# A change to a kernel

A Trainium2 kernel in raw Bass. Each change is traced through the code before it is run; then its result is given, and at the end why.

## The inputs

From the reference program:

~~~python
kernel_name = 'mk_xattn_ffn_d4_seqx_r8_e5c9c8'
~~~

The reference program's inputs, by name, type and shape:

~~~text
x: float32 [8, 128, 256]
ctx_1024: float32 [8, 128, 128]
fside_BxSx2_0: float32 [8, 128, 2]
mask_BxS2_bf1: bool [8, 128]
L0_xattn_Wq: float32 [256, 256]
L0_xattn_Wkv: float32 [128, 512]
L0_xattn_Wout: float32 [256, 256]
L0_xattn_bout: float32 [256]
L0_ffn_w_router: float32 [256, 16]
L0_ffn_we1: float32 [16, 256, 128]
L0_ffn_we3: float32 [16, 256, 128]
L0_ffn_we2: float32 [16, 128, 256]
L0_ffn_ws1: float32 [256, 512]
L0_ffn_ws3: float32 [256, 512]
L0_ffn_ws2: float32 [512, 256]
L1_xattn_Wq: float32 [256, 2048]
L1_xattn_Wk: float32 [128, 1024]
L1_xattn_Wv: float32 [128, 1024]
L1_xattn_Wo: float32 [2048, 256]
L1_ffn_gate_w: float32 [1024, 256]
L1_ffn_up_w: float32 [1024, 256]
L1_ffn_down_w: float32 [256, 1024]
L2_xattn_Wq: float32 [256, 256]
L2_xattn_Wkv: float32 [128, 512]
L2_xattn_Wout: float32 [256, 256]
L2_xattn_bout: float32 [256]
L2_ffn_w_gate: float32 [1024, 256]
L2_ffn_w_up: float32 [1024, 256]
L2_ffn_w_down: float32 [256, 1024]
L3_xattn_Wq: float32 [256, 256]
L3_xattn_Wkv: float32 [128, 512]
L3_xattn_Wout: float32 [256, 256]
L3_xattn_bout: float32 [256]
L3_ffn_gate_w: float32 [16, 256]
L3_ffn_W1: float32 [16, 176, 256]
L3_ffn_W2: float32 [16, 256, 176]
L3_ffn_W3: float32 [16, 176, 256]
L3_ffn_Ws1: float32 [352, 256]
L3_ffn_Ws2: float32 [256, 352]
L3_ffn_Ws3: float32 [352, 256]
~~~

## The kernel

This version passes the check below. Parts that the changes do not touch are left out, as marked.

~~~python
from contextlib import ExitStack
import concourse.bass as bass
from concourse import mybir
F32 = mybir.dt.float32
F32R = mybir.dt.float32r
I32 = mybir.dt.int32
U8 = mybir.dt.uint8
ALU = mybir.AluOpType
ACT = mybir.ActivationFunctionType
AX_X = mybir.AxisListType.X
P = 128
B, S, D = 8, 128, 256
T = B * S
H = T // 2
KC = D // P
NT = H // P
HEADS, HD = 32, 8
GL = 4
E = 16
# ... lines 20 to 22 left out
RW = 2304
FW = 3 * D
LK = 2 * D + P
LQ = LK + P
LW = LQ + 2 * D
# ... lines 28 to 33 stand in the diff
FFN_CHUNKS = [20, 8, 8, 25]
FFN_ROUTED = [True, False, False, True]
# ... lines 36 to 43 left out
def build(nc, x_t, ctx_t, pos_rows, mask_row, mask_col, rope_w, rope_b, router_w, ffn_w0, ffn_w1,
          ffn_w2, ffn_w3, gqa_w, cols, ident_in, tri_in, out, n_phases=8):
    ffn_w = [ffn_w0, ffn_w1, ffn_w2, ffn_w3]
    PHASES = [("rope", 0), ("ffn", 0), ("gqa", 0), ("ffn", 1), ("rope", 1), ("ffn", 2), ("rope", 2),
              ("ffn", 3)][:n_phases]
    with ExitStack() as ctx:
        def sb(name, shape, dt=F32):
            return ctx.enter_context(nc.sbuf_tensor(name, shape, dt))
        def sem(name):
            return ctx.enter_context(nc.semaphore(name))
        def f32(ap):
            return ap.bitcast(F32)
        PS = ctx.enter_context(nc.psum_tensor("PS", [P, 8, 512], F32))
        cw_tab = {f: nc.dram_tensor(f"cw_tab{f}", [E, T], F32, kind="Internal").ap() for f in (0, 3)}
        turned = nc.dram_tensor("turned", [8, P, 2, H], F32, kind="Internal").ap()
        X = sb("X", [P, KC, T])
        h_hi_t = sb("h_hi_t", [P, KC, T], F32R)
        h_lo_t = sb("h_lo_t", [P, KC, T], F32R)
        h_tok = sb("h_tok", [P, 2 * NT, D])
        ctx_hi = sb("ctx_hi", [P, T], F32R)
        ctx_lo = sb("ctx_lo", [P, T], F32R)
        cos_t = sb("cos_t", [P, T])
# ... lines 66 to 72 stand in the diff
        wr_lo = sb("wr_lo", [P, 2, KC, E], F32R)
        st6 = sb("st6", [P, NT, 6])
        mv = sb("mv", [P, 2 * NT, 2])
        sd = sb("sd", [P, 2 * NT])
# ... lines 77 to 82 stand in the diff
        AR = sb("AR", [P, RSZ], F32R)
        AF = sb("AF", [P, FSZ])
# ... lines 85 to 93 left out
        k_msk = r(4 * 1024).rearrange("p (n g j t) -> p n g j t", n=4, g=2, j=4)
        rw_hi_t, rw_lo_t = r(RW), r(RW)
# ... lines 96 to 102 stand in the diff
        v9 = f(B * HEADS * 9 + 32)
        v_heads = v9[:, 0:B * HEADS * 9].rearrange("p (b h d) -> p b h d", b=B, h=HEADS)
        o_feat = f(2 * 512).rearrange("p (c n) -> p c n", c=2)
# ... lines 106 to 113 stand in the diff
        w_lo_t = r(2 * FW).rearrange("p (s n) -> p s n", s=2)
# ... lines 115 to 158 left out
        mbias = f(T).rearrange("p (b k) -> p b k", b=B)
        qw_in = f(2 * FW).rearrange("p (s n) -> p s n", s=2)
        qw_a = f(2 * FW).rearrange("p (s n) -> p s n", s=2)
# ... lines 162 to 168 stand in the diff
        ln_xT, ln_st, ln_mv, ln_sd, ln_rs, ln_h, ln_hT = (
# ... lines 170 to 176 stand in the diff
        rp_wr, k_in, q_in = ([sem(f"{n}{i}") for i in range(2)] for n in ("rp_wr", "k_in", "q_in"))
        k_one, km, lg_mm, at_mx, mt_mm, mt_ok, st_mm, at_exp, at_av = (
            sem(n) for n in ("k_one", "km", "lg_mm", "at_mx", "mt_mm", "mt_ok", "st_mm", "at_exp", "at_av"))
        o_ev, o_bk, o_rc, a_ok, at_z, a_hi, a_lo, op_mm = (
            sem(n) for n in ("o_ev", "o_bk", "o_rc", "a_ok", "at_z", "a_hi", "a_lo", "op_mm"))
        w13_in, w2_in = [sem("w13_in0"), sem("w13_in1")], [sem("w2_in0"), sem("w2_in1")]
        cw_in = [sem("cw_in0"), sem("cw_in1")]
        w13_hi, w13_lo, w2_hi, w2_lo = (sem(n) for n in ("w13_hi", "w13_lo", "w2_hi", "w2_lo"))
        ab, sil, gm, g_cw, g_q, g_hi, g_lo, o_mm = (
            sem(n) for n in ("ab", "sil", "gm", "g_cw", "g_q", "g_hi", "g_lo", "o_mm"))
        r_pr, r_ev = sem("r_pr"), sem("r_ev")
# ... lines 188 to 194 left out
        lw_in = [sem("lw_in0"), sem("lw_in1")]
        lw_hi, lw_lo, lo_hi, lo_lo = (sem(n) for n in ("lw_hi", "lw_lo", "lo_hi", "lo_lo"))
        l_ctx, lq_mm, lq_ev, lk_mm, lk_ev, lv_mm, lv_ev = (
            sem(n) for n in ("l_ctx", "lq_mm", "lq_ev", "lk_mm", "lk_ev", "lv_mm", "lv_ev"))
        l_lg, l_add, l_max, l_sub, l_exp, l_sum, l_rcp, l_nrm, l_T, l_pT, l_av, l_ohi, l_olo, l_out = (
            sem(n) for n in ("l_lg", "l_add", "l_max", "l_sub", "l_exp", "l_sum", "l_rcp", "l_nrm", "l_T",
                             "l_pT", "l_av", "l_ohi", "l_olo", "l_out"))
        l_mk = sem("l_mk")
        s_out = sem("s_out")
        block = ctx.enter_context(nc.Block())
        def half(u):
# ... lines 206 to 212 stand in the diff
            return n // 2 - (1 if n % 2 == 0 else 0), range(n - (2 - n % 2), n)
        def wait_from_1(eng, sem_, n):
            if n > 0:
                eng.wait_ge(sem_, n)
        def rot_place(t):
            return "kq"[t % 4 // 2], t // 4, t % 2
# ... lines 219 to 228 left out
        def chain(eng, sem_, done=0):
# ... lines 230 to 255 left out
        def product(pe, dst, sides, start=True, stop=True):
            for i, (wh, wl, mh, ml) in enumerate(sides):
                pe.matmul(dst, wh, mh, start=start and i == 0, stop=False)
                pe.matmul(dst, wh, ml, start=False, stop=False)
                last = pe.matmul(dst, wl, mh, start=False, stop=stop and i == len(sides) - 1)
# ... lines 261 to 279 stand in the diff
                    sp.dma_start(turned[t], f32(rot[:, t % 4])).then_inc(rp_wr[t % 2], 16)
                def read(t):
                    side, u, m = rot_place(t)
                    dst, arrived, parts = (K_all, k_in, (0, 0, 1)) if side == "k" else (f32(q_aug), q_in, (0, 1, 0))
                    sp.wait_ge(rp_wr[t % 2], 16 * (4 * a + t // 2 + 1))
                    for s, part in enumerate(parts):
                        sp.dma_start(dst[32 * s:32 * s + 32, GL * m:GL * m + GL, half(u)],
# ... lines 287 to 295 stand in the diff
                routed, rb = FFN_ROUTED[fi], ROUTED_BASE.get(fi)
                sp.wait_ge(x_out, 2 * p)
                def w_load(c, s, first):
                    src = ffn_w[fi][c] if isinstance(c, int) else \
                        ffn_w[fi][bass.ds(c, 1)].rearrange("a p n -> (a p) n")
                    if not first:
                        sp.wait_ge(w13_lo, CHUNK_BASE[fi] + c - 1)
                    sp.dma_start(w_raw[:, s, 0:2 * D], src[:, 0:2 * D]).then_inc(w13_in[s], 16)
                    if not first:
                        sp.wait_ge(w2_lo, CHUNK_BASE[fi] + c - 1)
                    sp.dma_start(w_raw[:, s, 2 * D:FW], src[:, 2 * D:FW]).then_inc(w2_in[s], 16)
# ... lines 307 to 365 left out
            for u in range(2):
                sp.wait_ge(x_out, 2 * (len(PHASES) - 1) + u + 1)
                sp.dma_start(out.rearrange("(k p) t -> p k t", p=P)[:, :, half(u)],
                             X[:, :, half(u)]).then_inc(s_out, 16)
            sp.wait_ge(s_out, 32)
        @block.gpsimd
# ... lines 372 to 377 stand in the diff
                def add(t):
                    pool.wait_ge(rp_mul, 8 * a + t + 1)
                    pool.tensor_tensor(rot_a[t % 4], rot_a[t % 4], rot_b[t % 4],
                                       ALU.add).then_inc(rp_add, 1)
                def rest(t):
                    pool.wait_ge(rp_hi, 8 * a + t + 1)
                    pool.tensor_tensor(rot[:, t % 4, 1, :], rot_a[t % 4], f32(rot[:, t % 4, 0, :]),
                                       ALU.subtract).then_inc(rp_klo, 1)
                def masked(w):
                    b, c, v = unit(w)
                    if w % UNITS in (0, UNITS // 2):
                        pool.wait_ge(k_in[b // 4], 96 * (a + 1))
                    if w % UNITS >= 4:
                        pool.wait_ge(st_mm, 2 * (w - 4) + 2)
                    shape = [96, 2, 4, S]
                    pool.tensor_tensor(k_msk[0:96, w % 4],
                                       K_all[0:96, GL * c + 2 * v:GL * c + 2 * v + 2, b * S:b * S + S]
# ... lines 395 to 406 stand in the diff
                def split(c, s, part, hi, lo):
                    pool.wait_ge(hi, cb + c + 1)
                    src = qw[:, c, part] if FFN_MX[fi] else w_raw[:, s, part]
                    pool.tensor_tensor(w_lo_t[:, s, part], src, f32(w_hi_t[:, s, part]),
                                       ALU.subtract).then_inc(lo, 1)
# ... lines 412 to 452 left out
            def gqa():
# ... lines 454 to 461 left out
                def norm(g):
                    for u in range(2):
                        pool.wait_ge(l_rcp, 2 * g + u + 1)
                        v = ls_t[:, u].rearrange("p b h k -> p (b h) k")
                        pool.tensor_tensor(v, v, l_rc[:, u, :].unsqueeze(2).to_broadcast([P, 8, S]),
                                           ALU.mult).then_inc(l_nrm, 1)
# ... lines 468 to 490 left out
            for p, (kind, i) in enumerate(PHASES):
                if kind == "rope":
                    rope(i, p)
                elif kind == "ffn":
# ... lines 495 to 497 left out
        @block.scalar
# ... lines 499 to 511 stand in the diff
                    act.wait_ge(ln_mv, n + 1)
                    act.activation(sd[:, NT * u:NT * u + NT], mv[:, NT * u:NT * u + NT, 1], ACT.Sqrt,
                                   bias=col[:, 6:7]).then_inc(ln_sd, 1)
                    if u == 0 and meanwhile:
                        meanwhile()
                if mx:
                    for u in range(2):
                        act.wait_ge(ln_hT, 2 * p + u + 1)
                        act.activation(h_q_t[u], PS[:, 4 + 2 * u:6 + 2 * u, :], ACT.Copy).then_inc(h_f32, 1)
                for u in range(2):
                    n = 2 * p + u
                    if mx:
                        act.wait_ge(h_q, u + 1)
                        src = h_q_t[u]
                    else:
                        act.wait_ge(ln_hT, n + 1)
                        src = PS[:, 4 + 2 * u:6 + 2 * u, :]
                    act.activation(h_hi_t[:, :, half(u)], src, ACT.Copy).then_inc(h_hi, 1)
# ... lines 530 to 539 stand in the diff
                    act.wait_ge(rp_add, 8 * a + t + 1)
                    if t >= 4:
                        act.wait_ge(rp_wr[t % 2], 16 * (4 * a + t // 2 - 1))
                    act.activation(rot[:, t % 4, 0, :], rot_a[t % 4], ACT.Copy).then_inc(rp_hi, 1)
                def root(u):
                    act.wait_ge(ln_mv, 2 * p + u + 1)
                    act.activation(sd[:, NT * u:NT * u + NT], mv[:, NT * u:NT * u + NT, 1], ACT.Sqrt,
                                   bias=col[:, 6:7]).then_inc(ln_sd, 1)
                def normed_hi(u):
# ... lines 549 to 565 stand in the diff
                    act.wait_ge(mt_mm, w + 1)
                    act.activation(q_aug[96:100, g:g + 2, b * S:b * S + S],
                                   PS[0:4, 7, 0:2 * P].rearrange("p (g t) -> p g t", g=2),
                                   ACT.Copy).then_inc(mt_ok, 1)
                def probs(w, g):
# ... lines 571 to 573 left out
                    act.activation(pT[:, w % 2, 4 * g:4 * g + 4].rearrange("p h t -> p (h t)"), PS[:, 2 + g, :],
                                   ACT.Exp, scale=HD ** -0.5).then_inc(at_exp, 1)
                def o_copy(n):
                    act.wait_ge(at_av, 2 * n + 2)
                    wait_from_1(act, o_bk, n - 1)
                    act.activation(o_feat[:, n % 2, :], PS[:, 4, :], ACT.Copy).then_inc(o_ev, 1)
                def attn_hi(n):
# ... lines 581 to 587 stand in the diff
                    if i % 2 == 0 and i >= 6:
# ... lines 589 to 592 left out
                        o_copy(n - 1)
# ... lines 594 to 602 stand in the diff
                routed, mx = FFN_ROUTED[fi], FFN_MX[fi]
# ... lines 604 to 646 left out
                if mx:
                    for c in range(n):
# ... lines 649 to 653 left out
                            w13_split(c + 1, (c + 1) % 2, 0, c == 0)
# ... lines 655 to 660 stand in the diff
                w13_split(1, 1, 0, True)
# ... lines 662 to 673 left out
                for c in range(1, peeled(fi)):
                    if routed and c == 2:
                        act.wait_ge(cw_turn, 1 if fi == 0 else 2)
                        act.activation(r_lgT[0:E, :], PS[0:E, 4:6, :].rearrange("p a b -> p (a b)"),
                                       ACT.Copy).then_inc(cw_row, 1)
                    chunk(c, c % 2, c // 2, c == 1, False)
                loop_end, tail = pairs(n)
                with act.Fori(peeled(fi) // 2, loop_end) as i:
# ... lines 682 to 687 stand in the diff
                act.wait_ge(x_out, 2 * p)
                def split_qk(g, s, i):
# ... lines 690 to 694 left out
                    act.activation(l_hi_t[:, s, 0:LK], l_raw[:, s, 0:LK], ACT.Copy).then_inc(lw_hi, 1)
# ... lines 696 to 748 left out
            for p, (kind, i) in enumerate(PHASES):
                if kind == "rope":
                    rope(i, p)
                elif kind == "ffn":
                    ffn(i, p)
                else:
# ... lines 755 to 765 stand in the diff
                            tr = pe.transpose(PS[:, 4 + 2 * u + t // 2, (t % 2) * D + k * P:(t % 2) * D + k * P + P],
                                              X[:, k, u * H + t * P:u * H + t * P + P], ident[:])
                    tr.then_inc(ln_xT, 1)
            def ln_back(p, halves=range(2)):
                for u in halves:
                    pe.wait_ge(ln_h, 2 * p + u + 1)
                    for t in range(NT):
                        for k in range(KC):
                            tr = pe.transpose(PS[:, 4 + 2 * u + k, t * P:t * P + P],
                                              h_tok[:, NT * u + t, k * P:k * P + P], ident[:])
                    tr.then_inc(ln_hT, 1)
            def rope(a, p):
                def w(off, n):
# ... lines 779 to 787 stand in the diff
                        if side == "k":
                            wk = w(1024 + swapped * D + m * P, P)
                            sides = [(*wk, ctx_hi[:, half(u)], ctx_lo[:, half(u)])]
                        else:
                            sides = [(*w(swapped * 2 * D + k * D + m * P, P), h_hi_t[:, k, half(u)],
# ... lines 793 to 814 stand in the diff
                    wait_from_1(pe, at_mx, w_)
                    for g in range(2):
                        mm = pe.matmul(PS[:, g, :], q_aug[0:96, GL * c + 2 * v + g, b * S:b * S + S],
                                       k_msk[0:96, w_ % 4, g].rearrange("p j t -> p (j t)"), start=True, stop=True)
                    mm.then_inc(lg_mm, 1)
                def max_turn(w_):
                    pe.wait_ge(at_mx, w_ + 1)
                    wait_from_1(pe, mt_ok, w_)
                    for g in range(2):
                        tr = pe.transpose(PS[0:4, 7, g * P:g * P + P], row_max[:, w_ % 2, 4 * g:4 * g + 4], ident[:])
# ... lines 825 to 846 left out
                def o_back(n):
                    pe.wait_ge(o_ev, n + 1)
                    wait_from_1(pe, a_ok, n)
                    for i in range(GL):
                        tr = pe.transpose(PS[:, 5, i * P:i * P + P], o_feat[:, n % 2, i * P:i * P + P], ident[:])
                    tr.then_inc(o_bk, 1)
                def out_turn(n):
                    pe.wait_ge(a_ok, n + 1)
                    wait_from_1(pe, a_lo, n)
                    pe.transpose(PS[:, 6, 0:P], a_tok[:, n % 2, :], ident[:]).then_inc(at_z, 1)
                def project(u, m):
# ... lines 858 to 869 stand in the diff
                        score(w0 + i)
# ... lines 871 to 876 left out
                    if i >= 1:
# ... lines 878 to 883 stand in the diff
                weigh(w0 + UNITS - 1)
                pe.wait_ge(at_exp, 2 * UNITS * (a + 1))
# ... lines 886 to 893 left out
            def ffn(fi, p):
                n, cb = FFN_CHUNKS[fi], CHUNK_BASE[fi]
                ln_forward(p)
# ... lines 897 to 902 stand in the diff
                                                          h_lo_t[:, k, half(u)]) for k in range(KC)])
                    mm.then_inc(r_pr, 1)
                    pe.wait_ge(r_ev, ri + 1)
                    for j in range(2 * NT):
                        tr = pe.transpose(PS[:, 2, j * E:(j + 1) * E], r_lgT[0:E, j * P:(j + 1) * P], ident[0:E, 0:E])
                    tr.then_inc(r_mm, 1)
# ... lines 909 to 949 left out
                for c in range(1, peeled(fi)):
                    if FFN_ROUTED[fi] and c == 2:
                        pe.wait_ge(cw_ok, ri + 1)
                        pe.wait_ge(gm, 2 * (cb + 1) + 1)
                        for j in range(2 * NT):
                            tr = pe.transpose(PS[0:E, 4 + j // NT, j % NT * P:j % NT * P + P], r_m[:, j, :], ident[:])
# ... lines 956 to 966 left out
            def gqa(p):
# ... lines 968 to 1003 left out
                def head(g, s, first=False, last=False):
# ... lines 1005 to 1021 left out
                    for u in range(2):
# ... lines 1023 to 1028 left out
                        for b in range(4):
                            for h in range(2):
                                o = (b % 2) * 256 + h * P
                                tr = pe.transpose(PS[:, 4 + 2 * u + b // 2, o:o + P], ls_t[:, u, b, h, :], ident[:])
# ... lines 1033 to 1057 left out
        def _(dve):
            link_n = [0]
            def link(ins):
# ... lines 1061 to 1087 stand in the diff
                    dve.wait_ge(ln_xT, n + 1)
                    for t in range(NT):
# ... lines 1090 to 1114 left out
                for u in range(2):
# ... lines 1116 to 1123 left out
                        src = PS[:, 4 + 2 * u:6 + 2 * u, :]
                    dve.tensor_tensor(h_lo_t[:, :, half(u)], src, f32(h_hi_t[:, :, half(u)]),
# ... lines 1126 to 1137 stand in the diff
                        dve.wait_ge(low, 4 * a + n)
                    dve.tensor_tensor(rot_a[t % 4], PS[:, bank, :], cos_t[:, half(u)], ALU.mult)
                    dve.tensor_tensor(rot_b[t % 4], PS[:, bank + 1, :], sin_t[:, half(u)],
                                      ALU.mult).then_inc(rp_mul, 1)
                def rot_rest(t):
                    dve.wait_ge(rp_hi, 8 * a + t + 1)
                    dve.tensor_tensor(rot[:, t % 4, 1, :], rot_a[t % 4], f32(rot[:, t % 4, 0, :]),
                                      ALU.subtract).then_inc(rp_qlo, 1)
# ... lines 1146 to 1155 left out
                def norm(u):
                    n = 2 * p + u
                    dve.wait_ge(ln_sd, n + 1)
                    dve.reciprocal(rstd[:, NT * u:NT * u + NT], sd[:, NT * u:NT * u + NT]).then_inc(ln_rs, 1)
                    dve.wait_ge(ln_rs, n + 1)
                    for t in range(NT):
                        j = NT * u + t
                        s = dve.tensor_scalar(h_tok[:, j, :],
                                              PS[:, 4 + 2 * u + t // 2, (t % 2) * D:(t % 2) * D + D],
                                              mv[:, j, 0:1], rstd[:, j:j + 1], ALU.subtract, ALU.mult)
                    s.then_inc(ln_h, 1)
                def normed_lo(u):
                    dve.wait_ge(h_hi, 2 * p + u + 1)
# ... lines 1169 to 1194 stand in the diff
                    dve.tensor_reduce(row_max[:, w % 2, :], PS[:, 0:2, :].rearrange("p a (h t) -> p (a h) t", t=S),
# ... lines 1196 to 1216 left out
                w0, n0 = UNITS * a, 16 * a
                for i in range(UNITS + 1):
                    if i < UNITS:
                        row_maxima(w0 + i)
                    if i % 2 == 0 and i >= 6:
# ... lines 1222 to 1227 stand in the diff
                attn_lo(n0 + 15)
# ... lines 1229 to 1287 left out
            def ffn(fi, p):
                n, cb = FFN_CHUNKS[fi], CHUNK_BASE[fi]
                routed, mx = FFN_ROUTED[fi], FFN_MX[fi]
                def gate(c, u, free):
# ... lines 1292 to 1295 left out
                    dst = qg_b if mx else g_t
# ... lines 1297 to 1329 left out
                else:
# ... lines 1331 to 1356 left out
                        chunk(2 * i + 1)
# ... lines 1358 to 1375 stand in the diff
                                qw_s[:, s]).then_inc(qw_f, 1)
                def mx_end(g, s):
# ... lines 1378 to 1380 left out
                    dst = qw[:, g, :] if isinstance(g, int) else \
                        qw[:, bass.ds(g, 1), :].rearrange("p a n -> p (a n)")
                    dve.tensor_copy(dst, qw_b[:, s, :]).then_inc(qw_ok, 1)
# ... lines 1384 to 1442 left out
def laid_out(i):
    import numpy as np
    f4 = np.float32
# ... lines 1446 to 1457 left out
    rope = []
# ... lines 1459 to 1467 left out
    w3 = packed(padded(np.concatenate([n["L3_ffn_Ws1"], n["L3_ffn_W1"].reshape(-1, D)], 0).T, 1),
                padded(np.concatenate([n["L3_ffn_Ws3"], n["L3_ffn_W3"].reshape(-1, D)], 0).T, 1),
                padded(np.concatenate([n["L3_ffn_Ws2"].T, n["L3_ffn_W2"].transpose(0, 2, 1).reshape(-1, D)], 0), 0))
    gqa = []
    for g in range(G2):
        q = n["L1_xattn_Wq"][:, g * D:(g + 1) * D]
        k, v = (n[f"L1_xattn_{x}"][:, g * D2:(g + 1) * D2] for x in ("Wk", "Wv"))
# ... lines 1475 to 1493 stand in the diff
        cols=cols, ident_in=np.eye(P, dtype=f4), tri_in=tri)
def kernel(**inputs):
    import numpy as np
# ... lines 1497 to 1506 left out
~~~

## The check

Each version is built for the chip and then run in the instruction-level simulator with its race detector on. The run must end, and the outputs must be finite and agree with the reference within bounds. A version can fail by a data race, a semaphore race, a deadlock, NaN or inf, wrong values, a read of memory that it has not written, or a refusal by the build. The simulator fills memory that was never written with NaN and refuses most reads of bytes that still belong to an earlier tile. The race detector takes semaphore waits and drains, with what follows from them, as order. Queue order serves between TensorE's matmuls and transposes, except in the row-tile case below; on another engine it does not order a compute instruction's write after an earlier compute instruction's read, whatever the distance. It also counts as data races, when nothing orders them, two engines on one PSUM bank and 32-partition quadrant, reads included; two matmuls from different row tiles of one tiling mode into one bank and quadrant; and two Pool instructions in which different Q7 cores both read or both write the same 16 partitions, the cores being counted from each operand's start partition. A wait on an engine's compute instruction covers its earlier compute instructions. Most reads of SBUF or PSUM bytes last written under another tensor's name are refused, padding included.

## Change 1, to the kernel above

~~~diff
--- before.py
+++ after.py
@@ -28,6 +28,7 @@
 MASKED = 1e30
 TWO_PI_INV = 0.15915494309189535
 UNITS = 4 * B
+WARM = (8, 8, 4)
 PI_HI, PI_LO = 6.28125, 0.0019353071795864769
 ROUND = 12582912.0
 FP8_ROUND = 1.5 * 2.0 ** 20
@@ -66,7 +67,10 @@
         sin_t = sb("sin_t", [P, T])
         ident = sb("ident", [P, P])
         tri = sb("tri", [P, E, E])
-        col = sb("col", [P, 12])
+        col = sb("col", [P, 28])
+        turn_t = sb("turn_t", [P, 2, B, HD])
+        turns = sb("turns", [P, 2, B, HD])
+        pos8 = sb("pos8", [P, B, HD])
         bias_o = sb("bias_o", [P, 3, KC])
         wr_raw = sb("wr_raw", [P, 2, KC, E])
         wr_hi = sb("wr_hi", [P, 2, KC, E], F32R)
@@ -77,6 +81,7 @@
         rstd = sb("rstd", [P, 2 * NT])
         mcol8 = sb("mcol8", [P, B], U8)
         mcol = sb("mcol", [P, B])
+        exp_seed = sb("exp_seed", [P, 1])
         ctx_raw = h_tok[:, 0:4, :].rearrange("p a b -> p (a b)")
         RSZ = 8 * T + 4 * 1024 + 2 * RW
         FSZ = 25984
@@ -96,7 +101,6 @@
         f = carve(AF)
         pT = f(2048).rearrange("p (v h t) -> p v h t", v=2, h=8)
         K_all = f(8 * T).rearrange("p (g t) -> p g t", g=8)
-        turns = K_all[:, 0, :]
         rot = f(4 * T).bitcast(F32R).rearrange("p (n s t) -> p n s t", n=4, s=2)
         rw_raw = f(RW)
         f(FSZ - 8 * FW - 2048 - 12 * T - RW)
@@ -106,8 +110,8 @@
         a_tok = f(2 * P).rearrange("p (c d) -> p c d", c=2)
         row_max = f(2 * 8).rearrange("p (s h) -> p s h", s=2)
         o_rcp = f(2 * 16).rearrange("p (c h) -> p c h", c=2)
-        rot_ab = [f(2048).rearrange("p (s a t) -> p s a t", s=2, a=2),
-                  pT.rearrange("p v h t -> p (v h t)").rearrange("p (s a t) -> p s a t", s=2, a=2)]
+        rot_ab = [pT.rearrange("p v h t -> p (v h t)").rearrange("p (s a t) -> p s a t", s=2, a=2),
+                  f(2048).rearrange("p (s a t) -> p s a t", s=2, a=2)]
         rot_a, rot_b = ([rot_ab[i // 2][:, i % 2, x, :] for i in range(4)] for x in range(2))
         r = carve(AR)
         w_hi_t = r(2 * FW).rearrange("p (s n) -> p s n", s=2)
@@ -162,7 +166,9 @@
         qw_b = f(2 * FW).rearrange("p (s n) -> p s n", s=2)
         qw_s = f(2 * 3 * 32).rearrange("p (s i n) -> p s i n", s=2, i=3)
         qw = AF[:, FSZ - 8 * FW:FSZ].rearrange("p (c n) -> p c n", c=8)
-        s_const, s_x, s_ctx = sem("s_const"), sem("s_x"), sem("s_ctx")
+        s_const, s_late, s_ctx = sem("s_const"), sem("s_late"), sem("s_ctx")
+        s_x = [sem("s_x0"), sem("s_x1")]
+        s_tab, s_cos = sem("s_tab"), sem("s_cos")
         s_act0, s_dve0 = sem("s_act0"), sem("s_dve0")
         s_sin, s_ang = sem("s_sin"), sem("s_ang")
         x_out = sem("x_out")
@@ -170,7 +176,7 @@
             sem(n) for n in ("ln_xT", "ln_st", "ln_mv", "ln_sd", "ln_rs", "ln_h", "ln_hT"))
         h_fr, h_2, h_rd = sem("h_fr"), sem("h_2"), sem("h_rd")
         h_f32, h_q, h_hi, h_lo = sem("h_f32"), sem("h_q"), sem("h_hi"), sem("h_lo")
-        rw_in, rw_hi, rw_lo = sem("rw_in"), sem("rw_hi"), sem("rw_lo")
+        rw_in, rw_in0, rw_hi, rw_lo = sem("rw_in"), sem("rw_in0"), sem("rw_hi"), sem("rw_lo")
         v_one, v_mm, v_ev = sem("v_one"), sem("v_mm"), sem("v_ev")
         rp_mm, rp_mul, rp_add, rp_hi, rp_klo, rp_qlo = (
             sem(n) for n in ("rp_mm", "rp_mul", "rp_add", "rp_hi", "rp_klo", "rp_qlo"))
@@ -206,7 +212,7 @@
             return slice(u * H, (u + 1) * H)
         def wait_x(eng, p, u):
             if p == 0:
-                eng.wait_ge(s_x, 16)
+                eng.wait_ge(s_x[u], 16)
             else:
                 eng.wait_ge(x_out, 2 * (p - 1) + u + 1)
         def pairs(n):
@@ -261,19 +267,24 @@
             return last
         @block.sync
         def _(sp):
-            sp.dma_start(X[:], x_t.rearrange("(k p) t -> p k t", p=P)).then_inc(s_x, 16)
+            sp.dma_start(ident[:], ident_in).then_inc(s_const, 16)
             sp.dma_start(col[:], cols).then_inc(s_const, 16)
-            sp.dma_start(cos_t[:], pos_rows).then_inc(s_const, 16)
-            sp.dma_start(ident[:], ident_in).then_inc(s_const, 16)
+            sp.dma_start(pos8[:], pos_rows.rearrange("b p d -> p b d")).then_inc(s_const, 16)
             sp.dma_start(ctx_raw, ctx_t).then_inc(s_ctx, 16)
-            sp.dma_start(tri[:], tri_in.rearrange("p (i j) -> p i j", i=E)).then_inc(s_const, 16)
-            sp.dma_start(bias_o[:], rope_b.rearrange("l p k -> p l k")).then_inc(s_const, 16)
-            sp.dma_start(wr_raw[:], router_w.rearrange("l p k e -> p l k e")).then_inc(s_const, 16)
-            sp.dma_start(mcol8[:], mask_col).then_inc(s_const, 16)
+            sp.dma_start(rw_raw[:, 4 * D:7 * D], rope_w[0][:, 4 * D:7 * D]).then_inc(rw_in0, 16)
+            for u in range(2):
+                sp.dma_start(X[:, :, half(u)], x_t.rearrange("(k p) t -> p k t", p=P)[:, :, half(u)]
+                             ).then_inc(s_x[u], 16)
+            sp.dma_start(rw_raw[:, 0:4 * D], rope_w[0][:, 0:4 * D]).then_inc(rw_in, 16)
+            sp.dma_start(rw_raw[:, 7 * D:RW], rope_w[0][:, 7 * D:RW]).then_inc(rw_in, 16)
+            sp.dma_start(bias_o[:], rope_b.rearrange("l p k -> p l k")).then_inc(s_late, 16)
+            sp.dma_start(wr_raw[:], router_w.rearrange("l p k e -> p l k e")).then_inc(s_late, 16)
+            sp.dma_start(mcol8[:], mask_col).then_inc(s_late, 16)
+            sp.dma_start(tri[:], tri_in.rearrange("p (i j) -> p i j", i=E)).then_inc(s_late, 16)
             def rope_moves(a, p):
                 if p > 0:
                     sp.wait_ge(x_out, 2 * (p - 1))
-                sp.dma_start(rw_raw, rope_w[a]).then_inc(rw_in, 16)
+                    sp.dma_start(rw_raw, rope_w[a]).then_inc(rw_in, 16)
                 def write(t):
                     low, n = low_parts(t)
                     sp.wait_ge(low, 4 * a + n)
@@ -287,9 +298,20 @@
                                      turned[t, :, part, :].rearrange("(g r) t -> r g t", g=GL)
                                      ).then_inc(arrived[u], 16)
                 write(0)
-                for t in range(1, 8):
-                    write(t)
-                    read(t - 1)
+                read(0)
+                write(1)
+                write(2)
+                read(1)
+                write(3)
+                read(2)
+                read(3)
+                write(4)
+                write(5)
+                read(4)
+                read(5)
+                write(6)
+                write(7)
+                read(6)
                 read(7)
             def ffn_loads(fi, p):
                 n, cb = FFN_CHUNKS[fi], CHUNK_BASE[fi] - (8 if fi > 1 else 0)
@@ -372,6 +394,9 @@
         def _(pool):
             def rope(a, p):
                 if a > 0:
+                    pool.wait_ge(rw_hi, a + 2)
+                    pool.tensor_tensor(rw_lo_t, rw_raw, f32(rw_hi_t), ALU.subtract).then_inc(rw_lo, 1)
+                if a > 0:
                     pool.wait_ge(x_out, 2 * p)
                 pool.memset(v9[:, B * HEADS * 9:], 0.0)
                 pool.memset(v_heads[:, :, :, 8:9], 1.0).then_inc(v_one, 1)
@@ -395,12 +420,22 @@
                                        .unsqueeze(2).to_broadcast(shape),
                                        col[0:96, 2:6].unsqueeze(1).unsqueeze(3).to_broadcast(shape),
                                        ALU.mult).then_inc(km, 1)
-                for t in range(8):
-                    add(t)
-                    if rot_place(t)[0] == "k":
-                        rest(t)
-                for w in range(UNITS * a, UNITS * a + UNITS):
-                    masked(w)
+                add(0)
+                rest(0)
+                add(1)
+                rest(1)
+                add(2)
+                add(3)
+                add(4)
+                rest(4)
+                masked(UNITS * a)
+                masked(UNITS * a + 1)
+                add(5)
+                rest(5)
+                for i in range(2, UNITS):
+                    masked(UNITS * a + i)
+                    if i in (3, 5):
+                        add(6 + i // 5)
             def ffn(fi):
                 n, cb = FFN_CHUNKS[fi], CHUNK_BASE[fi]
                 routed, rb = FFN_ROUTED[fi], ROUTED_BASE.get(fi)
@@ -499,13 +534,14 @@
         def _(act):
             act.wait_ge(s_ctx, 16)
             act.activation(ctx_hi[:], ctx_raw, ACT.Copy).then_inc(s_act0, 1)
-            act.wait_ge(s_const, 7 * 16)
-            act.activation(wr_hi[:], wr_raw[:], ACT.Copy).then_inc(s_act0, 1)
-            act.wait_ge(rw_in, 16)
-            act.activation(rw_hi_t, rw_raw, ACT.Copy).then_inc(rw_hi, 1)
-            act.wait_ge(s_ang, 13)
-            act.activation(cos_t[:], cos_t[:], ACT.Sin).then_inc(s_sin, 1)
-            act.activation(sin_t[:], sin_t[:], ACT.Sin).then_inc(s_sin, 1)
+            act.wait_ge(s_ang, 7)
+            act.activation(turn_t[:], turn_t[:], ACT.Sin).then_inc(s_sin, 1)
+            act.wait_ge(rw_in0, 16)
+            act.activation(rw_hi_t[:, 4 * D:7 * D], rw_raw[:, 4 * D:7 * D], ACT.Copy).then_inc(rw_hi, 1)
+            for x, table in enumerate((cos_t, sin_t)):
+                act.wait_ge(s_tab, x + 1)
+                act.activation(table[:], PS[:, 2 * x:2 * x + 2, :].rearrange("p a b -> p (a b)"),
+                               ACT.Copy).then_inc(s_cos, 1)
             def layernorm(p, mx, meanwhile=None, then=None):
                 for u in range(2):
                     n = 2 * p + u
@@ -530,10 +566,7 @@
                     if then:
                         then(u)
             def rope(a, p):
-                if p > 0:
-                    act.wait_ge(rw_in, 16 * (a + 1))
-                    act.activation(rw_hi_t, rw_raw, ACT.Copy).then_inc(rw_hi, 1)
-                for n in range(4):
+                def own_heads(n):
                     act.activation(k_msk[96:100, n], col[96:100, 8:12].unsqueeze(1).unsqueeze(3)
                                    .to_broadcast([4, 2, 4, S]), ACT.Copy).then_inc(k_one, 1)
                 def rot_hi(t):
@@ -549,17 +582,32 @@
                     act.wait_ge(ln_hT, 2 * p + u + 1)
                     act.activation(h_hi_t[:, :, half(u)], PS[:, 4 + 2 * u:6 + 2 * u, :], ACT.Copy).then_inc(h_hi, 1)
                 root(0)
+                own_heads(0)
+                own_heads(1)
+                if p == 0:
+                    act.wait_ge(rw_in, 32)
+                    act.activation(rw_hi_t[:, 0:4 * D], rw_raw[:, 0:4 * D], ACT.Copy)
+                    act.activation(rw_hi_t[:, 7 * D:RW], rw_raw[:, 7 * D:RW], ACT.Copy).then_inc(rw_hi, 1)
                 rot_hi(0)
                 normed_hi(0)
+                rot_hi(1)
                 root(1)
+                act.activation(exp_seed[:], col[:, 6:7], ACT.Exp)
+                own_heads(2)
+                own_heads(3)
+                rot_hi(2)
+                rot_hi(3)
                 normed_hi(1)
-                for t in range(1, 8):
-                    rot_hi(t)
+                rot_hi(4)
+                rot_hi(5)
                 act.wait_ge(v_mm, a + 1)
                 for n in range(4):
                     act.activation(v_heads[:, 2 * n:2 * n + 2, :, 0:8].rearrange("p b h d -> p (b h) d"),
                                    PS[:, 4 + n, :].rearrange("p (h d) -> p h d", d=HD),
                                    ACT.Copy).then_inc(v_ev, 1)
+                if p == 0:
+                    act.wait_ge(s_late, 4 * 16)
+                    act.activation(wr_hi[:], wr_raw[:], ACT.Copy).then_inc(s_act0, 1)
                 def max_row(w):
                     b, c, v = unit(w)
                     g = GL * c + 2 * v
@@ -581,7 +629,7 @@
                     b, c = n % 16 // 2, n % 2
                     act.wait_ge(at_z, n + 1)
                     act.activation(h_hi_t[:, c, b * S:b * S + S], PS[:, 6, 0:P], ACT.Copy).then_inc(a_hi, 1)
-                act.wait_ge(rp_qlo, 4 * (a + 1))
+                act.wait_ge(rp_klo, 4 * (a + 1))
                 w0, n0 = UNITS * a, 16 * a
                 for i in range(UNITS + 1):
                     w, n = w0 + i, n0 + i // 2
@@ -594,9 +642,15 @@
                     for g in range(2):
                         if i >= 1:
                             probs(w - 1, g)
+                    if i in (3, 5):
+                        rot_hi(6 + i // 5)
                 o_copy(n0 + 15)
                 attn_hi(n0 + 14)
                 attn_hi(n0 + 15)
+            def next_rope_hi(p):
+                if p + 1 < len(PHASES) and PHASES[p + 1][0] == "rope":
+                    act.wait_ge(rw_in, 16 * (PHASES[p + 1][1] + 2))
+                    act.activation(rw_hi_t, rw_raw, ACT.Copy).then_inc(rw_hi, 1)
             def ffn(fi, p):
                 n, cb = FFN_CHUNKS[fi], CHUNK_BASE[fi]
                 lb = cb - (8 if fi > 1 else 0)
@@ -655,6 +709,7 @@
                         if c:
                             g_split(c - 1, 1, c == 1)
                         w2_split(c, c % 2, 0, c < 2)
+                    next_rope_hi(p)
                     g_split(n - 1, 0, False)
                     g_split(n - 1, 1, False)
                     return
@@ -682,6 +737,8 @@
                     chunk(2 * i, 0, i, False, False)
                     chunk(2 * i + 1, 1, i, False, False)
                 for c in tail:
+                    if c == n - 1:
+                        next_rope_hi(p)
                     chunk(c, c % 2, c // 2, False, c == n - 1)
                 g_split(n - 1, 1, False)
             def gqa(p):
@@ -755,11 +812,15 @@
                     gqa(p)
         @block.tensor
         def _(pe):
-            pe.wait_ge(s_const, 7 * 16)
-            pe.wait_ge(s_act0, 2)
-            pe.wait_ge(s_dve0, 2)
-            def ln_forward(p):
-                for u in range(2):
+            pe.wait_ge(s_const, 3 * 16)
+            for x in range(2):
+                pe.wait_ge(s_sin, x + 1)
+                for b in range(B):
+                    tr = pe.transpose(PS[:, 2 * x + b // 4, b % 4 * S:b % 4 * S + S],
+                                      turn_t[:, x, b, :].unsqueeze(1).to_broadcast([P, P // HD, HD]), ident[:])
+                tr.then_inc(s_tab, 1)
+            def ln_forward(p, halves=range(2)):
+                for u in halves:
                     wait_x(pe, p, u)
                     for t in range(NT):
                         for k in range(KC):
@@ -779,9 +840,11 @@
                     return rw_hi_t[:, off:off + n], rw_lo_t[:, off:off + n]
                 def rotate(t):
                     side, u, m = rot_place(t)
-                    bank = 2 * (t % 2)
-                    if t >= 2:
-                        pe.wait_ge(rp_mul, 8 * a + t - 1)
+                    bank = 2 * (t % 2) if t < 6 else 5
+                    if t == 6:
+                        pe.wait_ge(v_ev, 4 * (a + 1))
+                    elif t >= 2:
+                        pe.wait_ge(rp_mul, 8 * a + (t - 1 if t < 6 else t))
                     if side == "q":
                         pe.wait_ge(h_lo, 2 * p + u + 1)
                     for swapped in range(2):
@@ -793,22 +856,41 @@
                                       h_lo_t[:, k, half(u)]) for k in range(KC)]
                         mm = product(pe, PS[:, bank + swapped, :], sides)
                     mm.then_inc(rp_mm, 1)
-                ln_forward(p)
-                pe.wait_ge(rw_hi, a + 1)
-                pe.wait_ge(rw_lo, a + 1)
-                rotate(0)
-                rotate(1)
+                def busy(n, bank):
+                    for _ in range(n):
+                        pe.matmul(PS[:, bank, :], ctx_hi[:, 0:P], ctx_hi[:, 0:512], start=True, stop=True)
+                if p == 0:
+                    pe.wait_ge(s_dve0, 1)
+                    pe.wait_ge(rw_lo, 1)
+                    pe.wait_ge(s_cos, 2)
+                    rotate(0)
+                    rotate(1)
+                    ln_forward(p)
+                else:
+                    ln_forward(p, [0])
+                    pe.wait_ge(rw_lo, a + 2)
+                    rotate(0)
+                    rotate(1)
+                    ln_forward(p, [1])
                 ln_back(p, [0])
+                pe.wait_ge(rw_lo, a + 2)
+                pe.wait_ge(rp_mul, 8 * a + 1)
+                busy(WARM[0], 0)
                 rotate(2)
+                rotate(3)
+                rotate(4)
+                rotate(5)
                 ln_back(p, [1])
-                for t in range(3, 8):
-                    rotate(t)
+                pe.wait_ge(rp_mul, 8 * a + 5)
+                busy(WARM[1], 0)
+                pe.wait_ge(h_lo, 2 * p + 2)
                 wv = w(1536, D)
                 for b in range(B):
                     c = slice(b * S, b * S + S)
                     mm = product(pe, PS[:, 4 + b // 2, (b % 2) * D:(b % 2) * D + D],
                                  [(ctx_hi[:, c], ctx_lo[:, c], *wv)])
                 mm.then_inc(v_mm, 1)
+                busy(WARM[2], 0)
                 def score(w_):
                     b, c, v = unit(w_)
                     pe.wait_ge(km, w_ + 1)
@@ -858,12 +940,13 @@
                     product(pe, PS[:, 2 * m + u, :],
                             [(*w(1792 + k * D + m * P, P), h_hi_t[:, k, half(u)], h_lo_t[:, k, half(u)])
                              for k in range(KC)]).then_inc(op_mm, 1)
-                pe.wait_ge(k_one, 4 * (a + 1))
-                pe.wait_ge(v_one, a + 1)
-                pe.wait_ge(v_ev, 4 * (a + 1))
-                pe.wait_ge(rp_mul, 8 * (a + 1))
+                pe.wait_ge(rp_mul, 8 * a + 6)
                 w0, n0 = UNITS * a, 16 * a
                 for i in range(UNITS + 1):
+                    if i == 1:
+                        pe.wait_ge(k_one, 4 * (a + 1))
+                        pe.wait_ge(v_one, a + 1)
+                        pe.wait_ge(v_ev, 4 * (a + 1))
                     if i in (0, UNITS // 2):
                         pe.wait_ge(q_in[i // (UNITS // 2)], 96 * (a + 1))
                     if i < UNITS:
@@ -878,6 +961,10 @@
                         score_t(w0 + i - 1)
                     if i % 2 == 1 and i >= 5:
                         out_turn(n0 + i // 2 - 2)
+                    if i in (0, 2):
+                        rotate(6 + i // 2)
+                    if i == 3:
+                        pe.wait_ge(rp_mul, 8 * (a + 1))
                 pe.wait_ge(at_mx, UNITS * (a + 1))
                 pe.wait_ge(a_lo, n0 + 8)
                 project(0, 0)
@@ -897,6 +984,9 @@
                 ln_back(p)
                 if FFN_ROUTED[fi]:
                     ri = 0 if fi == 0 else 1
+                    if fi == 0:
+                        pe.wait_ge(s_act0, 2)
+                        pe.wait_ge(s_dve0, 2)
                     for u in range(2):
                         pe.wait_ge(h_lo, 2 * p + u + 1)
                         mm = product(pe, PS[0:E, u, :], [(wr_hi[:, ri, k, :], wr_lo[:, ri, k, :], h_hi_t[:, k, half(u)],
@@ -1061,27 +1151,28 @@
                 link_n[0] += 1
                 ins.then_inc(q_step, 1)
                 dve.wait_ge(q_step, link_n[0])
-            dve.wait_ge(s_act0, 1)
-            dve.tensor_tensor(ctx_lo[:], ctx_raw, f32(ctx_hi[:]),
-                              ALU.subtract).then_inc(s_dve0, 1)
-            dve.wait_ge(s_act0, 2)
-            dve.tensor_tensor(wr_lo[:], wr_raw[:], f32(wr_hi[:]), ALU.subtract).then_inc(s_dve0, 1)
-            dve.wait_ge(s_const, 7 * 16)
-            link(dve.tensor_copy(mcol[:], mcol8[:]))
             ang_n = [0]
             def turn_step(ins):
                 ang_n[0] += 1
                 ins.then_inc(s_ang, 1)
                 dve.wait_ge(s_ang, ang_n[0])
-            ang = h_tok[:, 4:8, :].rearrange("p a b -> p (a b)")
-            turn_step(dve.tensor_scalar(ang, cos_t[:], col[:, 0:1], None, ALU.mult))
-            for dst, shift in ((sin_t, 0.0), (cos_t, 1.5707963267948966)):
-                turn_step(dve.tensor_scalar(dst[:], ang, shift, None, ALU.add))
-                turn_step(dve.tensor_scalar(turns, dst[:], TWO_PI_INV, ROUND, ALU.mult, ALU.add))
-                turn_step(dve.tensor_scalar(turns, turns, ROUND, None, ALU.subtract))
-                turn_step(dve.scalar_tensor_tensor(dst[:], turns, -PI_HI, dst[:], ALU.mult, ALU.add))
-                turn_step(dve.scalar_tensor_tensor(dst[:], turns, -PI_LO, dst[:], ALU.mult, ALU.add))
-                turn_step(dve.tensor_scalar(dst[:], dst[:], 3.1415925, -3.1415925, ALU.min, ALU.max))
+            dve.wait_ge(s_const, 3 * 16)
+            turn_step(dve.tensor_tensor(turn_t[:, 1], pos8[:], col[:, 12:20].unsqueeze(1).to_broadcast([P, B, HD]),
+                                        ALU.mult))
+            turn_step(dve.tensor_scalar(turn_t[:, 0], turn_t[:, 1], 1.5707963267948966, None, ALU.add))
+            turn_step(dve.tensor_scalar(turns[:], turn_t[:], TWO_PI_INV, ROUND, ALU.mult, ALU.add))
+            turn_step(dve.tensor_scalar(turns[:], turns[:], ROUND, None, ALU.subtract))
+            turn_step(dve.scalar_tensor_tensor(turn_t[:], turns[:], -PI_HI, turn_t[:], ALU.mult, ALU.add))
+            turn_step(dve.scalar_tensor_tensor(turn_t[:], turns[:], -PI_LO, turn_t[:], ALU.mult, ALU.add))
+            turn_step(dve.tensor_scalar(turn_t[:], turn_t[:], 3.1415925, -3.1415925, ALU.min, ALU.max))
+            dve.wait_ge(s_sin, 1)
+            dve.tensor_tensor(turn_t[:, 1], turn_t[:, 1], col[:, 20:28].unsqueeze(1).to_broadcast([P, B, HD]),
+                              ALU.mult).then_inc(s_sin, 1)
+            dve.wait_ge(s_act0, 1)
+            dve.tensor_tensor(ctx_lo[:], ctx_raw, f32(ctx_hi[:]), ALU.subtract).then_inc(s_dve0, 1)
+            dve.wait_ge(rw_hi, 1)
+            dve.tensor_tensor(rw_lo_t[:, 4 * D:7 * D], rw_raw[:, 4 * D:7 * D], f32(rw_hi_t[:, 4 * D:7 * D]),
+                              ALU.subtract).then_inc(rw_lo, 1)
             def layernorm(p, mx, between=None, then=None):
                 for u in range(2):
                     n = 2 * p + u
@@ -1126,12 +1217,9 @@
                                       ALU.subtract).then_inc(h_lo, 1)
                     if then:
                         then(u)
-            def rope_weights_lo(a):
-                dve.wait_ge(rw_hi, a + 1)
-                dve.tensor_tensor(rw_lo_t, rw_raw, f32(rw_hi_t), ALU.subtract).then_inc(rw_lo, 1)
             def rope(a, p):
                 def rot_mul(t):
-                    u, bank = rot_place(t)[1], 2 * (t % 2)
+                    u, bank = rot_place(t)[1], (2 * (t % 2) if t < 6 else 5)
                     dve.wait_ge(rp_mm, 8 * a + t + 1)
                     if t >= 4:
                         low, n = low_parts(t - 4)
@@ -1169,26 +1257,35 @@
                     dve.tensor_tensor(h_lo_t[:, :, half(u)], PS[:, 4 + 2 * u:6 + 2 * u, :],
                                       f32(h_hi_t[:, :, half(u)]), ALU.subtract).then_inc(h_lo, 1)
                 if p == 0:
-                    rope_weights_lo(a)
+                    dve.wait_ge(s_cos, 2)
+                    rot_mul(0)
+                    rot_mul(1)
                 stats(0)
                 if p == 0:
-                    dve.wait_ge(s_sin, 2)
-                    link(dve.tensor_scalar(sin_t[:], sin_t[:], col[:, 1:2], None, ALU.mult))
-                rot_mul(0)
+                    dve.wait_ge(rw_hi, 2)
+                    dve.tensor_tensor(rw_lo_t[:, 0:4 * D], rw_raw[:, 0:4 * D], f32(rw_hi_t[:, 0:4 * D]), ALU.subtract)
+                    dve.tensor_tensor(rw_lo_t[:, 7 * D:RW], rw_raw[:, 7 * D:RW], f32(rw_hi_t[:, 7 * D:RW]),
+                                      ALU.subtract).then_inc(rw_lo, 1)
+                else:
+                    rot_mul(0)
                 norm(0)
+                if p > 0:
+                    rot_mul(1)
+                normed_lo(0)
                 stats(1)
-                normed_lo(0)
-                norm(1)
-                rot_mul(1)
                 rot_mul(2)
-                normed_lo(1)
                 rot_mul(3)
                 rot_rest(2)
+                norm(1)
                 rot_rest(3)
-                for t in range(4, 8):
-                    rot_mul(t)
-                rot_rest(6)
-                rot_rest(7)
+                rot_mul(4)
+                normed_lo(1)
+                rot_mul(5)
+                if p == 0:
+                    dve.wait_ge(s_act0, 2)
+                    dve.tensor_tensor(wr_lo[:], wr_raw[:], f32(wr_hi[:]), ALU.subtract).then_inc(s_dve0, 1)
+                    dve.wait_ge(s_late, 4 * 16)
+                    link(dve.tensor_copy(mcol[:], mcol8[:]))
                 def row_maxima(w):
                     dve.wait_ge(lg_mm, w + 1)
                     wait_from_1(dve, mt_mm, w - 1)
@@ -1222,6 +1319,10 @@
                         attn_lo(n0 + i // 2 - 3)
                     if i % 2 == 0 and i >= 4:
                         o_norm(n0 + i // 2 - 2)
+                    if i in (0, 2):
+                        rot_mul(6 + i // 2)
+                    if i in (4, 6):
+                        rot_rest(4 + i // 2)
                 residual(0)
                 attn_lo(n0 + 14)
                 o_norm(n0 + 15)
@@ -1358,18 +1459,16 @@
                     for c in tail:
                         chunk(c)
                     g_rest(n - 1, 1)
-                if p + 1 < len(PHASES) and PHASES[p + 1][0] == "rope":
-                    rope_weights_lo(PHASES[p + 1][1])
                 for u in range(2):
                     dve.wait_ge(o_mm, 2 * (cb + n) - 1 + u)
                     for m in range(KC):
                         s = dve.tensor_tensor(X[:, m, half(u)], PS[:, 2 * m + u, :], X[:, m, half(u)], ALU.add)
                     s.then_inc(x_out, 1)
             def gqa(p):
+                layernorm(p, False)
                 dve.wait_ge(l_mk, 16)
                 link(dve.tensor_scalar(mbias.rearrange("p b k -> p (b k)"), mask8, MASKED, -MASKED,
                                        ALU.mult, ALU.add))
-                layernorm(p, False)
                 def mx_front(g, s, i):
                     dve.wait_ge(qw_ld[s], 16 * (i + 1))
                     quant_front(dve, chain(dve, qw_1, 6 * g), qw_in[:, s, :], qw_a[:, s, :], qw_b[:, s, :],
@@ -1475,19 +1574,19 @@
         gqa.append(np.concatenate([chunks(q).reshape(P, -1), k, v,
                                    chunks(n["L1_xattn_Wo"][g * D:(g + 1) * D]).reshape(P, -1)], 1))
     p = np.arange(P)
-    cols = np.zeros((P, 12), f4)
-    cols[:, 0] = np.where((p % 4) // 2 == 0, 1.0, 10000.0 ** -0.5)
-    cols[:, 1] = np.where(p % 2 == 0, -1.0, 1.0)
+    d = np.arange(HD)
+    cols = np.zeros((P, 28), f4)
+    cols[:, 12:20] = np.where((d % 4) // 2 == 0, 1.0, 10000.0 ** -0.5)
+    cols[:, 20:28] = np.where(d % 2 == 0, -1.0, 1.0)
     for j in range(4):
         cols[:, 2 + j] = (p % 32) // HD == j
     cols[:, 6] = LN_EPS
     cols[96:100, 8:12] = -np.eye(4)
     tri = np.tile(np.tril(np.ones((E, E), f4), -1).reshape(1, -1), (P, 1))
-    pos = n["fside_BxSx2_0"].reshape(T, 2).T
     mask = n["mask_BxS2_bf1"].view(np.uint8)
     return dict(
         x_t=n["x"].reshape(T, D).T, ctx_t=n["ctx_1024"].reshape(T, P).T,
-        pos_rows=pos[(p % HD) // 4], mask_row=mask.reshape(1, T), mask_col=mask.T,
+        pos_rows=n["fside_BxSx2_0"][:, :, d // 4], mask_row=mask.reshape(1, T), mask_col=mask.T,
         rope_w=np.stack(rope), rope_b=np.stack([n[f"L{l}_xattn_bout"].reshape(KC, P).T for l in (0, 2, 3)]),
         router_w=np.stack([chunks(n["L0_ffn_w_router"]), chunks(n["L3_ffn_gate_w"].T)]),
         ffn_w0=w0, ffn_w1=w1, ffn_w2=w2, ffn_w3=w3, gqa_w=np.stack(gqa),
~~~

### Trace

1. Hunks in order.
   - WARM is (8, 8, 4). `col` grows to 28 columns. `turn_t`, `turns`, `pos8` and `exp_seed` are new SBUF tensors, and `turns` no longer aliases `K_all`.
   - `rot_ab` swaps: slots 0,1 now lie over `pT`, slots 2,3 in their own area.
   - Semaphores: `s_late`, `s_x[2]`, `s_tab`, `s_cos`, `rw_in0`.
   - Sync: X is loaded in halves, the rope-0 weights in three pieces, and the write/read order of `turned` changes.
   - Pool: makes `rw_lo_t` for a > 0, reorders add/rest/masked, moves add(6), add(7) into the masked loop.
   - Scalar: table sines, PSUM copies to `cos_t`/`sin_t`, `own_heads`, `next_rope_hi`, new rot_hi order, `wr_hi` late.
   - Tensor: table transposes into banks 0-3, `ln_forward(p, halves)`, `busy` on bank 0, rotate(6), rotate(7) on banks 5,6 inside the attention loop. For p > 0, rotate(0), rotate(1) stand between the two ln_forward halves.
   - Vector: table chain, new rope order, `rope_weights_lo` removed from the end of ffn, `mbias` after layernorm.
   - Host: `cols` and `pos_rows` laid out anew.

2. Table chain. `turn_step` runs 7 times (mult, add, two turns steps, two scalar_tensor_tensor, min/max), and scalar waits `s_ang, 7`. Scalar's Sin increments `s_sin` to 1. Vector waits 1, rewrites `turn_t[:, 1]` and increments to 2. PE waits 1 for x=0 and 2 for x=1. The second increment comes only after the first was seen, so the counts are unambiguous. The transpose of `turn_t[:, x, b]` broadcast over 16 groups gives partition 8r+d, and columns 12:28 are indexed by d = p % 8. The values match the old `p % 4` and `p % 2` forms.

3. Are banks 0-3 free for rotate(0) in phase 0? Scalar copies banks 0-1 and 2-3, each with `s_cos`, and PE has `pe.wait_ge(s_cos, 2)` before `rotate(0)`. That line closes it. `s_dve0` 1 gives `ctx_lo`, and `rw_lo` 1 gives columns 4D:7D = 768:1792... 4D is 1024 and 7D is 1792, which corrects the number. The k weights of rotate(0) and rotate(1) lie at 1024 + swapped*256 + m*128, up to 1536, inside the piece.

4. Rope weight counts. `rw_in` gets two DMAs, and scalar waits 32, the full total. Then `rw_hi` is 2 and `rw_lo` is 2. For a=1: `rw_in` 16*(1+2)=48, `rw_hi` 3 = a+2, `rw_lo` 3 = a+2. For a=2: 64, 4, 4. The three sides agree. Every consumer of the late pieces, rotate(2) on, stands after `pe.wait_ge(rw_lo, a + 2)`.

5. Deadlock in phase 0? Vector: rot_mul(0), rot_mul(1), stats(0) (`ln_xT` 1, PE after rotate(1)), then `rw_hi` 2. Scalar reaches it after root(0), which needs only `ln_mv`. norm(0) releases ln_back(0), normed_hi(0), normed_lo(0), then rotate(2). SP's read(1) stands behind write(2), which needs `rp_qlo` from rot_rest(2). That needs rot_hi(2) and add(2), and add(2) precedes masked(0) on Pool. k_in[0] reaches 96 from read(0), read(1). No cycle appears.

6. `busy`. busy(8, 0) follows `rp_mul` 8a+1, so rot_mul(0) has read bank 0. The second follows 8a+5, and rot_mul(4) has read bank 0. The third follows with no new reader of bank 0. The score waits `rp_mul` 8a+6, covering banks 0-3.

7. rotate(6): banks 5,6, after `pe.wait_ge(v_ev, 4 * (a + 1))`, so the V copies of banks 4-7 are over. rotate(7) waits `rp_mul` 8a+7, so rot_mul(6) has read both. The PE's `if i == 3` wait on 8(a+1) precedes out_turn (i >= 5) on bank 6. The o_back call is in lines left out. Its data needs o_copy(0), which needs two units of `at_av`, so it cannot be early in practice. Exact placement is unseen.

8. The `rot_ab` swap: t = 6,7 use slots 2,3, now apart from `pT`, while probs write `pT` from i = 1. Slots 0,1 over `pT` are last used by t = 4,5. Scalar's `rp_klo` 4(a+1) wait puts `rest(4)`, `rest(5)` before the loop. This overlap closes.

9. Phase p > 0 on PE. The lines are:
   `ln_forward(p, [0])`, `pe.wait_ge(rw_lo, a + 2)`, `rotate(0)`, `rotate(1)`, `ln_forward(p, [1])`.
   What did the old order guarantee? Old ln_forward looped u = 0,1, with `eng.wait_ge(x_out, 2 * (p - 1) + u + 1)`, so x_out 2(p-1)+2 had been seen before rotate(0). With p = 4 that was 8. Now rotate(0) follows only x_out >= 7.

10. Who uses banks 0-3 then? The end of ffn on vector, phase 3:
    `dve.wait_ge(o_mm, 2 * (cb + n) - 1 + u)`, then for m in 0,1 `PS[:, 2 * m + u, :]` is added to X, then x_out. For u=0 it reads banks 0 and 2 and gives x_out 7. For u=1 it reads banks 1 and 3 and gives x_out 8. rotate(0) has bank = 0 and writes `PS[:, bank + swapped, :]`, banks 0 and 1. rotate(1) writes 2 and 3. So rotate(0)'s swapped product goes into bank 1 while vector may still read bank 1.

11. Does another wait order it? rotate(t) waits `rp_mul` only for t >= 2 and `h_lo` only on the q side; both first tiles are k. The remaining wait is `rw_lo` a+2 = 3. Its producer used to be vector (`rope_weights_lo`); now it is Pool, after `pool.wait_ge(rw_hi, a + 2)` and before `pool.wait_ge(x_out, 2 * p)`. `rw_hi` comes from `next_rope_hi`, which scalar issues before the last g_split, behind `rw_in` 48. SP sends that DMA after x_out 2(p-1) = 6. None of these carries x_out 8. ln_forward(p,[0]) writes banks 4,5 and waits only on x_out 7. Eight transposes then lie between x_out 7 and rotate(0), against two 512-column vector adds, so overlap is likely in time too.

12. The access pair is PE write and vector read on bank 1 (and bank 3 for rotate(1)), all quadrants. The Trainium skill's PSUM page says two engines on one bank and quadrant at once raise a collision, so semaphores must guard by bank. Here it is even the same bytes. p = 6 after ffn 2 repeats it with x_out 11 against 12.

13. Remaining places. `mbias` after layernorm in gqa is later on vector than before; its consumers' waits are partly unseen. `wr_hi`/`wr_lo` are waited for by PE with `s_act0` 2 and `s_dve0` 2 in ffn 0. `mcol` follows `s_late` 64. Nothing there comes ahead of step 12.

14. Weighing: phases 0 to 3 show no fault in the printed lines. At phase 4 the k rotations overwrite banks 1 and 3 without any order against vector's second-half residual add. The detector should report it whatever the values, and no earlier fault was traced. The forecast is a data race on PSUM.

Verdict before the run: it fails with a data race (chance of passing: 6 in 100).

### Result

The version was refused by the build.

~~~text
AssertionError: matmul: the stationary operand (lhsT) lowers to [[128, 128], [0, 16], [1, 8]], which must be a [K, M] pattern with exactly one free dimension (got 3 dims including the partition dim); slice or rearrange lhsT so its free dims merge (the compiler back end: "RHS AP can only have one free dimension")
  line 1603, in kernel: build(nc, *args)
  line 813, in build: @block.tensor
  line 819, in _: tr = pe.transpose(PS[:, 2 * x + b // 4, b % 4 * S:b % 4 * S + S],
~~~

## Trying a fix

The build rejects the stationary operand of the table transposes. `turn_t[:, x, b, :]` is 8 contiguous elements, and `.unsqueeze(1).to_broadcast([P, P // HD, HD])` repeats them 16 times, hence `[[128, 128], [0, 16], [1, 8]]`: 128 partitions and two free dims. Steps 0 and 1 cannot merge, and only one free dim is allowed. The repeats must therefore exist in memory. `cos_t` and `sin_t` each hold B * 16 * HD = 1024 elements and are unused until scalar's copies, which wait for `s_tab`, so they can hold the expanded values without new space. No other printed stationary operand is broadcast. The patch also mends what steps 9 to 12 found: `rotate(0)` and `rotate(1)` need `x_out` at 2p before they write banks 1 and 3.

~~~diff
--- before.py
+++ after.py
@@ -170,4 +170,6 @@
         s_x = [sem("s_x0"), sem("s_x1")]
         s_tab, s_cos = sem("s_tab"), sem("s_cos")
+        wide = [P, B, P // HD, HD]
+        cos_w, sin_w = (x[:].rearrange("p (b r d) -> p b r d", b=B, d=HD) for x in (cos_t, sin_t))
         s_act0, s_dve0 = sem("s_act0"), sem("s_dve0")
         s_sin, s_ang = sem("s_sin"), sem("s_ang")
@@ -536,5 +538,6 @@
             act.activation(ctx_hi[:], ctx_raw, ACT.Copy).then_inc(s_act0, 1)
             act.wait_ge(s_ang, 7)
-            act.activation(turn_t[:], turn_t[:], ACT.Sin).then_inc(s_sin, 1)
+            act.activation(turn_t[:, 1], turn_t[:, 1], ACT.Sin)
+            act.activation(cos_w, turn_t[:, 0].unsqueeze(2).to_broadcast(wide), ACT.Sin).then_inc(s_sin, 1)
             act.wait_ge(rw_in0, 16)
             act.activation(rw_hi_t[:, 4 * D:7 * D], rw_raw[:, 4 * D:7 * D], ACT.Copy).then_inc(rw_hi, 1)
@@ -818,5 +821,5 @@
                 for b in range(B):
                     tr = pe.transpose(PS[:, 2 * x + b // 4, b % 4 * S:b % 4 * S + S],
-                                      turn_t[:, x, b, :].unsqueeze(1).to_broadcast([P, P // HD, HD]), ident[:])
+                                      (cos_t, sin_t)[x][:, b * S:b * S + S], ident[:])
                 tr.then_inc(s_tab, 1)
             def ln_forward(p, halves=range(2)):
@@ -869,4 +872,5 @@
                 else:
                     ln_forward(p, [0])
+                    pe.wait_ge(x_out, 2 * p)
                     pe.wait_ge(rw_lo, a + 2)
                     rotate(0)
@@ -1167,5 +1171,6 @@
             turn_step(dve.tensor_scalar(turn_t[:], turn_t[:], 3.1415925, -3.1415925, ALU.min, ALU.max))
             dve.wait_ge(s_sin, 1)
-            dve.tensor_tensor(turn_t[:, 1], turn_t[:, 1], col[:, 20:28].unsqueeze(1).to_broadcast([P, B, HD]),
+            dve.tensor_tensor(sin_w, turn_t[:, 1].unsqueeze(2).to_broadcast(wide),
+                              col[:, 20:28].unsqueeze(1).unsqueeze(1).to_broadcast(wide),
                               ALU.mult).then_inc(s_sin, 1)
             dve.wait_ge(s_act0, 1)
~~~

Each transpose now reads 128 contiguous columns, and the counts of `s_sin` stay 1 and 2. Scalar overwrites each table only after `s_tab` reports its transposes done. The added `x_out` wait needs only vector's residual adds, so it closes no cycle. The risks are the broadcast patterns with three free dims, which `own_heads` and `masked` already use, and a race hidden in left-out lines, such as bank 5 or 7 early in the attention loop. Chance of passing: 66 in 100.

The patched version passed the check.

The run confirms that the patched version passes; it was not run on a chip. Real bytes in `cos_t` and `sin_t` cure the refusal. No run tested the `x_out` wait alone, so the race is not proven by a run. The wait gives up the overlap of `rotate(0)` and `rotate(1)` with vector's second residual add. It could stand after the unswapped product of `rotate(0)`, which writes only bank 0.

## Why change 1 failed

The Trainium skill's TensorE page gives a transpose as `out = in.T @ identity` and a matmul as `lhsT.T @ rhs`, so the data takes the stationary place. The message supplies the rule for that place: exactly one free dimension. Before the change the tables were computed at full width in `cos_t` and `sin_t` by VectorE and ScalarE, and TensorE had no part in them.

On a chip. The build refuses this version, so no program exists and nothing reaches a chip.

The trace in hindsight. Step 2 went wrong. It took the transpose of `turn_t[:, x, b]` "broadcast over 16 groups" and checked only the semaphore counts and the value order, partition 8r+d. It assumed that TensorE takes this broadcast, with its two free dims, in its stationary operand. Step 14 repeats the error in saying that phases 0 to 3 show no fault.

The race of steps 9 to 12 was never reached by a run, since the build stopped first. By the printed lines it is there: at phase 4 `rotate(0)` and `rotate(1)` followed the waits on `x_out` 7 and `rw_lo` 3, neither of which covers `x_out` 8, so VectorE could still be reading banks 1 and 3. The patched version does not have it, because `pe.wait_ge(x_out, 2 * p)` stands before both. That fault could not come ahead of a build refusal.

To carry over. When a change gives a TensorE transpose or matmul a stationary operand with more than one free dimension, as a broadcast view can have, write out the steps and counts and check that the free dimensions merge into one. Do this before tracing semaphores, since the build refusal comes before any race.
